# A change to a kernel

A Trainium2 kernel in Tile for eight cores. Each change is traced through the code before it is run; then its result is given, and at the end why.

## The reference

~~~python
import numpy as np
import jax
import jax.numpy as jnp
def _softmax(x, axis=-1):
    return jax.nn.softmax(x, axis=axis)
def _gelu(x):
    return jax.nn.gelu(x, approximate=True)
def _silu(x):
    return jax.nn.silu(x)
def _sigmoid(x):
    return jax.nn.sigmoid(x)
def _layernorm(x, axis=-1, eps=1e-05):
    m = jnp.mean(x, axis=axis, keepdims=True)
    v = jnp.var(x, axis=axis, keepdims=True)
    return (x - m) / jnp.sqrt(v + eps)
def _scatter_add(tgt, idx, src, axis=0):
    return tgt.at[idx].add(src)
def _segment_sum(src, seg, n):
    return jax.ops.segment_sum(src, seg, n)
kernel_name = 'mk_seq_postln_d1_jaxref_r4_ce4fcf'
def setup_float32(seed: int=0):
    np.random.seed(seed)
    _w = jnp.asarray
    def _L0_attn_setup():
        import jax, jax.numpy as jnp
        import numpy as np
        B, N, D = (2, 512, 256)
        H, FD, HD = (16, 16, 64)
        ENC = 128
        EPS = 1e-12
        RD = 4.0
        RRD = 2.0
        R2 = float(np.sqrt(2.0))
        def taylor_exp(x):
            x2 = (x[..., :, None] * x[..., None, :]).reshape(*x.shape[:-1], FD * FD) / R2
            return jnp.concatenate([jnp.ones_like(x[..., :1]), x / RRD, x2 / RD], axis=-1)
        key = jax.random.key(0)
        ks = jax.random.split(key, 7)
        s = 1.0 / np.sqrt(D)
        x = jax.random.normal(ks[0], (B, N, D), dtype=jnp.float32)
        Wq = jax.random.normal(ks[1], (H * FD, D), dtype=jnp.float32) * s
        Wk = jax.random.normal(ks[2], (H * FD, D), dtype=jnp.float32) * s
        Wv = jax.random.normal(ks[3], (H * HD, D), dtype=jnp.float32) * s
        Wk_enc = jax.random.normal(ks[4], (H * FD, D), dtype=jnp.float32) * s
        Wv_enc = jax.random.normal(ks[5], (H * HD, D), dtype=jnp.float32) * s
        Wout = jax.random.normal(ks[6], (D, H * HD), dtype=jnp.float32) * s
        return {'x': x, 'Wq': Wq, 'Wk': Wk, 'Wv': Wv, 'Wk_enc': Wk_enc, 'Wv_enc': Wv_enc, 'Wout': Wout}
    _L0_attn_in = _L0_attn_setup()
    def _L0_ffn_setup():
        import jax, jax.numpy as jnp
        import numpy as np
        E, H, I = (8, 256, 1024)
        B, S = (4, 512)
        key = jax.random.key(0)
        k0, k1, k2, k3 = jax.random.split(key, 4)
        s = 0.02
        return {'hidden_states': jax.random.normal(k0, (B, S, H), dtype=jnp.float32), 'w1': jax.random.normal(k1, (E, H, I), dtype=jnp.float32) * s, 'b1': jnp.zeros((E, I), dtype=jnp.float32), 'w2': jax.random.normal(k2, (E, I, H), dtype=jnp.float32) * s, 'b2': jnp.zeros((E, H), dtype=jnp.float32), 'wr': jax.random.normal(k3, (H, E), dtype=jnp.float32) * s, 'br': jnp.zeros((E,), dtype=jnp.float32)}
    _L0_ffn_in = _L0_ffn_setup()
    _d = {'L0_attn_x': _L0_attn_in['x'], 'L0_attn_Wq': _L0_attn_in['Wq'], 'L0_attn_Wk': _L0_attn_in['Wk'], 'L0_attn_Wv': _L0_attn_in['Wv'], 'L0_attn_Wk_enc': _L0_attn_in['Wk_enc'], 'L0_attn_Wv_enc': _L0_attn_in['Wv_enc'], 'L0_attn_Wout': _L0_attn_in['Wout'], 'L0_ffn_w1': _L0_ffn_in['w1'], 'L0_ffn_b1': _L0_ffn_in['b1'], 'L0_ffn_w2': _L0_ffn_in['w2'], 'L0_ffn_b2': _L0_ffn_in['b2'], 'L0_ffn_wr': _L0_ffn_in['wr'], 'L0_ffn_br': _L0_ffn_in['br']}
    _x0 = _d['L0_attn_x']
    _d['L0_attn_x'] = jax.random.normal(jax.random.fold_in(jax.random.key(0), 1), (8, 512, 256), dtype=_x0.dtype)
    del _x0
    return _d
def reference_float32(L0_attn_x, L0_attn_Wq, L0_attn_Wk, L0_attn_Wv, L0_attn_Wk_enc, L0_attn_Wv_enc, L0_attn_Wout, L0_ffn_w1, L0_ffn_b1, L0_ffn_w2, L0_ffn_b2, L0_ffn_wr, L0_ffn_br):
    def _L0_attn_ref(x, Wq, Wk, Wv, Wk_enc, Wv_enc, Wout):
        import jax, jax.numpy as jnp
        import numpy as np
        B, N, D = (2, 512, 256)
        H, FD, HD = (16, 16, 64)
        ENC = 128
        EPS = 1e-12
        RD = 4.0
        RRD = 2.0
        R2 = float(np.sqrt(2.0))
        def taylor_exp(x):
            x2 = (x[..., :, None] * x[..., None, :]).reshape(*x.shape[:-1], FD * FD) / R2
            return jnp.concatenate([jnp.ones_like(x[..., :1]), x / RRD, x2 / RD], axis=-1)
        b, n, _ = x.shape
        q = (x @ Wq.T).reshape(b, n, H, FD).transpose(0, 2, 1, 3)
        k = (x @ Wk.T).reshape(b, n, H, FD).transpose(0, 2, 1, 3)
        v = (x @ Wv.T).reshape(b, n, H, HD).transpose(0, 2, 1, 3)
        x_enc = x[:, :ENC]
        k_enc = (x_enc @ Wk_enc.T).reshape(b, ENC, H, FD).transpose(0, 2, 1, 3)
        v_enc = (x_enc @ Wv_enc.T).reshape(b, ENC, H, HD).transpose(0, 2, 1, 3)
        k_enc_f = taylor_exp(k_enc)
        q_f = taylor_exp(q)
        k_f = taylor_exp(k)
        A_qk = jnp.einsum('bhnd,bhmd->bhnm', q_f, k_f)
        A_qk = jnp.tril(A_qk)
        y1 = jnp.einsum('bhnm,bhme->bhne', A_qk, v)
        A_qk2 = jnp.einsum('bhnd,bhmd->bhnm', q_f, k_enc_f)
        y2 = jnp.einsum('bhnm,bhme->bhne', A_qk2, v_enc)
        k_state = k_enc_f.sum(axis=2, keepdims=True) + jnp.cumsum(k_f, axis=2)
        z = 1.0 / ((q_f * k_state).sum(axis=-1) + EPS)
        out = (y1 + y2) * z[..., None]
        out = out.transpose(0, 2, 1, 3).reshape(b, n, H * HD)
        return out @ Wout.T
    def _L0_ffn_ref(hidden_states, w1, b1, w2, b2, wr, br):
        import jax, jax.numpy as jnp
        import numpy as np
        E, H, I = (8, 256, 1024)
        B, S = (4, 512)
        b, s, h = hidden_states.shape
        x = hidden_states.reshape(-1, h)
        logits = x @ wr + br
        probs = jax.nn.softmax(logits, axis=-1)
        top_p, top_i = jax.lax.top_k(probs, 2)
        gate = top_p[:, 0] / (top_p[:, 0] + top_p[:, 1])
        top1 = top_i[:, 0]
        out = jnp.zeros_like(x)
        n_experts = w1.shape[0]
        for e in range(n_experts):
            hmid = jax.nn.gelu(x @ w1[e] + b1[e], approximate=False)
            hout = hmid @ w2[e] + b2[e]
            mask = top1 == e
            out = out + jnp.where(mask[:, None], hout * gate[:, None], 0.0)
        return out.reshape(b, s, h)
    x = L0_attn_x
    x = _layernorm(x + _L0_attn_ref(x, L0_attn_Wq, L0_attn_Wk, L0_attn_Wv, L0_attn_Wk_enc, L0_attn_Wv_enc, L0_attn_Wout), axis=-1)
    x = _layernorm(x + _L0_ffn_ref(x, L0_ffn_w1, L0_ffn_b1, L0_ffn_w2, L0_ffn_b2, L0_ffn_wr, L0_ffn_br), axis=-1)
    return x
_drawn_inputs = setup_float32
def setup_float32(seed=0):
    import zlib
    import numpy as np
    out = dict(_drawn_inputs(seed))
    spreads = {'L0_ffn_b1': (0.0, 0.409), 'L0_ffn_b2': (0.0, 0.1), 'L0_ffn_br': (0.0, 0.1)}
    factors = {}
    for name, (base, spread) in spreads.items():
        noise = np.random.default_rng([zlib.crc32(name.encode()), seed]).standard_normal(out[name].shape)
        drawn = base * np.exp(spread * noise) if base else spread * noise
        out[name] = jnp.asarray(drawn.astype(out[name].dtype))
    for name, factor in factors.items():
        out[name] = (out[name] * factor).astype(out[name].dtype)
    return out
def setup_inputs():
    return {k: jnp.asarray(v).astype(jnp.bfloat16) for k, v in setup_float32(0).items()}
def reference(**inputs):
    out = reference_float32(**{k: v.astype(jnp.float32) for k, v in inputs.items()})
    return jax.tree.map(lambda v: v.astype(jnp.bfloat16), out)
~~~

## The kernel

This version passes the check below.

~~~python
from collections import deque
import concourse.bass as bass
from concourse import mybir
from concourse.masks import make_identity
from concourse.replica_groups import PhysicalAddress, get_dma_mask_from_physical, logical_to_physical_core_id
DT = mybir.dt
AF = mybir.ActivationFunctionType
ALU = mybir.AluOpType
BF = DT.bfloat16
F32 = DT.float32
AX = mybir.AxisListType
P = 128
NT = 4
D = 256
H = 16
HD = 64
E = 8
I = 1024
def input_shard_spec():
    return {"L0_attn_x": (("core_a", "core_b", "hbm"), None, None)}
def kernel(tc, ins, outs):
    nc = tc.nc
    out = outs[0]
    from contextlib import ExitStack
    with ExitStack() as st:
        cp = st.enter_context(tc.tile_pool(name="const", bufs=1))
        wk = st.enter_context(tc.tile_pool(name="work", bufs=2))
        body(tc, nc, ins, out, cp, wk)
def body(tc, nc, ins, out, cp, wk):
    with tc.manual_schedule(engines={mybir.EngineType.PE, mybir.EngineType.Activation, mybir.EngineType.DVE}):
        with tc.tile_pool(name="psum", bufs=1, space=bass.MemoryType.PSUM) as ps:
            ctx = attention(tc, nc, ins, cp, wk, ps)
        with tc.tile_pool(name="psum2", bufs=1, space=bass.MemoryType.PSUM) as ps:
            ffn(tc, nc, out, cp, wk, ps, **ctx)
def attention(tc, nc, ins, cp, wk, ps):
    V, S, G, T = nc.vector, nc.scalar, nc.gpsimd, nc.tensor
    x_d = ins["L0_attn_x"]
    g = lambda n: ins["L0_" + n][:]
    def ct(shape, dt, name):
        return cp.tile(shape, dt, name=name)
    uid = [0]
    def psS(dt=F32, shape=None):
        uid[0] += 1
        return ps.tile(shape or [P, 1024], dt, name=f"S{uid[0]}", tag="S", bufs=2)
    def psY(dt=F32, shape=None):
        uid[0] += 1
        return ps.tile(shape or [P, 512], dt, name=f"Y{uid[0]}", tag="Y", bufs=3)
    def psM(dt=F32, shape=None):
        uid[0] += 1
        return ps.tile(shape or [P, 512], dt, name=f"M{uid[0]}", tag="M", bufs=1)
    warm = ct([P, 512], BF, "warm")
    wsc = ct([P, 8], F32, "wsc")
    def keep_warm(n, w=512):
        p_ = psY()
        for _ in range(n):
            T.matmul(p_[:, 0:w], lhsT=warm[:, 0:P], rhs=warm[:, 0:w], start=True, stop=True, skip_group_check=True)
    V.memset(warm[:], 0.0)
    hm = ct([P, 8], F32, "hm")
    V.memset(hm[:], 1.0)
    G.affine_select(hm[:], hm[:], pattern=[[-16, 8]], compare_op=ALU.is_ge, fill=0.0, base=0, channel_multiplier=1)
    G.affine_select(hm[:], hm[:], pattern=[[16, 8]], compare_op=ALU.is_ge, fill=0.0, base=15, channel_multiplier=-1)
    ident = ct([P, P], BF, "ident")
    make_identity(nc, ident[:])
    ones = ct([P, 512], BF, "ones")
    V.memset(ones[:], 1.0)
    tris = ct([P, P], BF, "tris")
    G.affine_select(tris[:], ones[:, 0:P], pattern=[[1, P]], compare_op=ALU.is_ge, fill=0.0, base=-1, channel_multiplier=-1)
    mhalf = ct([P, 1], F32, "mhalf")
    V.memset(mhalf[:], -0.5)
    iota_h = ct([P, 512], DT.float16, "iota_h")
    G.iota(iota_h[:], pattern=[[1, 512]], base=1, channel_multiplier=0, allow_small_or_imprecise_dtypes=True)
    iota8 = ct([P, E], F32, "iota8")
    S.activation(wsc[:], warm[:, 0:8], AF.Gelu)
    xT = ct([P, 2, 512], BF, "xT")
    wqT = ct([P, 2, D], BF, "wqT")
    wkT = ct([P, 2, D], BF, "wkT")
    wkeT = ct([P, 2, D], BF, "wkeT")
    wvT = ct([P, 2, 1024], BF, "wvT")
    wveT = ct([P, 2, 1024], BF, "wveT")
    WO = ct([P, 8, 272], BF, "WO")
    for d_, s_ in ((xT, x_d[0]), (wqT, g("attn_Wq")), (wkT, g("attn_Wk")), (wkeT, g("attn_Wk_enc")),
                   (wveT, g("attn_Wv_enc")), (wvT, g("attn_Wv")), (WO[:, :, 0:256], g("attn_Wout"))):
        nc.sync.dma_start_transpose(out=d_[:, :, :], in_=s_)
    wo = ct([P, 2, 1024], BF, "wo")
    nc.sync.dma_start(out=wo[:], in_=g("attn_Wout").rearrange("(t p) d -> p t d", p=P))
    w1 = [ct([P, 2, I], BF, f"w1_{e}") for e in range(E)]
    w2 = [ct([P, 8, D], BF, f"w2_{e}") for e in range(E)]
    for e in range(E):
        nc.sync.dma_start(out=w1[e][:], in_=g("ffn_w1")[e].rearrange("(k p) i -> p k i", p=P))
        nc.sync.dma_start(out=w2[e][:], in_=g("ffn_w2")[e].rearrange("(k p) d -> p k d", p=P))
    wr = ct([P, 2, E], BF, "wr")
    nc.scalar.dma_start(out=wr[:], in_=g("ffn_wr").rearrange("(t p) e -> p t e", p=P))
    br_p = ct([P, E], BF, "br_p")
    G.memset(br_p[:], 0.0)
    nc.scalar.dma_start(out=br_p[0:1, :], in_=g("ffn_br").rearrange("(o e) -> o e", o=1))
    b1_p = ct([P, I], BF, "b1_p")
    G.memset(b1_p[:], 0.0)
    nc.scalar.dma_start(out=b1_p[0:E, :], in_=g("ffn_b1"))
    b2_r = ct([P, E, D], BF, "b2_r")
    G.memset(b2_r[:], 0.0)
    nc.scalar.dma_start(out=b2_r[0:1, :, :], in_=g("ffn_b2").rearrange("(o e) d -> o e d", o=1))
    keep_warm(7)
    qf = ct([P, 2, 512], BF, "qf")
    kT = ct([P, 2, 512], BF, "kT")
    keT = ct([P, 2, P], BF, "keT")
    qm = [wk.tile([P, 8, 512], BF, name=f"qm{t}", tag="big") for t in range(2)]
    def proj_qk(w_, t, n_):
        p_ = psY()
        for dk in range(2):
            T.matmul(p_[:, 0:n_], lhsT=w_[:, dk, t * P:(t + 1) * P], rhs=xT[:, dk, 0:n_], start=dk == 0, stop=dk == 1)
        return p_[:, 0:n_]
    def mask_q(t):
        for h in range(8):
            V.tensor_scalar(qm[t][:, h, :], qf[:, t, :], hm[:, h:h + 1], None, ALU.mult)
    qp = [proj_qk(wqT, t, 512) for t in range(2)]
    V.tensor_copy(qf[:, 0, :], qp[0])
    S.copy(qf[:, 1, :], qp[1])
    mask_q(0)
    for t in range(2):
        S.copy(kT[:, t, :], proj_qk(wkT, t, 512))
    for t in range(2):
        S.copy(keT[:, t, :], proj_qk(wkeT, t, P))
    V.tensor_scalar(iota8[:], iota_h[:, 0:E], -1.0, None, ALU.add)
    vt = [ct([P, H, 65], BF, f"v{m}") for m in range(5)]
    for m in range(5):
        G.memset(vt[m][:, :, 64:65], 1.0)
    def v_half(m, hf):
        def f():
            p_ = psY()
            w_, tt = (wveT, 0) if m == 0 else (wvT, m - 1)
            for dk in range(2):
                T.matmul(p_[:], lhsT=xT[:, dk, tt * P:(tt + 1) * P], rhs=w_[:, dk, hf * 512:(hf + 1) * 512],
                         start=dk == 0, stop=dk == 1)
            S.copy(vt[m][:, 8 * hf:8 * hf + 8, 0:64], p_[:].rearrange("p (h e) -> p h e", e=64))
        return f
    every = ct([P, 8, NT, D], BF, "every")
    G.memset(every[:], 0.0)
    IW = ct([P, 2, 264], BF, "IW")
    lc = ct([P, 2, E], F32, "lc")
    def wout_prep():
        p_ = psM()
        for k in range(8):
            for dk in range(2):
                T.matmul(p_[:, k * E:(k + 1) * E], lhsT=wo[:, dk, k * P:(k + 1) * P], rhs=wr[:, dk, :], start=dk == 0, stop=dk == 1)
        for dk in range(2):
            T.matmul(p_[:, 64:72], lhsT=ones[:, 0:P], rhs=wr[:, dk, :], start=dk == 0, stop=dk == 1)
        T.matmul(p_[:, 72:80], lhsT=ones[:, 0:P], rhs=br_p[:], start=True, stop=True)
        V.tensor_copy(WO[:, :, 256:264], p_[:, 0:64].rearrange("p (k e) -> p k e", e=E))
        V.tensor_copy(lc[:], p_[:, 64:80].rearrange("p (k e) -> p k e", e=E))
    G.memset(IW[:], 0.0)
    for dk in range(2):
        G.tensor_copy(IW[:, dk, dk * P:(dk + 1) * P], ident[:])
        G.tensor_copy(IW[:, dk, 256:264], wr[:, dk, :])
    b1T = ct([P, 8, E], F32, "b1T")
    def b1_prep():
        p_ = psM()
        for m in range(8):
            T.matmul(p_[:, m * E:(m + 1) * E], lhsT=b1_p[:, m * P:(m + 1) * P], rhs=ident[:, 0:E], start=True, stop=True)
        V.tensor_copy(b1T[:], p_[:, 0:64].rearrange("p (k e) -> p k e", e=E))
    yn = [wk.tile([P, 1024], BF, name=f"yn{j}", tag="yn", bufs=2) for j in range(NT)]
    x1 = ct([P, NT, D], F32, "x1")
    x1b = ct([P, NT, D], BF, "x1b")
    oh = ct([P, NT, 2, E], BF, "oh")
    gate = ct([P, NT], F32, "gate")
    dl = ct([P, NT], F32, "dl")
    ORDER = (1, 2, 3, 0)
    fill = deque()
    Atiles, R, N = {}, {}, {}
    NA = 14
    def do_fill(budget):
        while fill and budget > 0:
            c_, f_ = fill.popleft()
            if f_ is not None:
                f_()
            budget -= c_
    def score_unit(j, t, m):
        s_ = psS()
        k_ = keT[:, t, :] if m == 0 else kT[:, t, (m - 1) * P:m * P]
        for q_ in range(2):
            T.matmul(s_[:, q_ * 512:(q_ + 1) * 512], lhsT=k_, rhs=qm[t][:, 4 * q_:4 * q_ + 4, j * P:(j + 1) * P],
                     start=True, stop=True)
        uid[0] += 1
        a_ = wk.tile([P, 8, P], BF, name=f"A{uid[0]}", tag="A", bufs=NA)
        S.activation(a_[:], s_[:].rearrange("p (h n) -> p h n", n=P), AF.Square, bias=1.0, scale=0.25)
        V.tensor_scalar(a_[:], a_[:], 1.0, None, ALU.add)
        if m == j + 1:
            G.affine_select(a_[:], a_[:], pattern=[[0, 8], [1, P]], compare_op=ALU.is_ge, fill=0.0, base=0, channel_multiplier=-1)
        Atiles[(j, t, m)] = a_
    def av_group(j, t, half):
        y_ = psY()
        yv = y_[:, 0:260].rearrange("p (h e) -> p h e", e=65)
        h0 = t * 8 + half * 4
        def head(i_):
            def f():
                for m in range(j + 2):
                    T.matmul(yv[:, i_, :], lhsT=Atiles[(j, t, m)][:, half * 4 + i_, :], rhs=vt[m][:, h0 + i_, :],
                             start=m == 0, stop=m == j + 1, skip_group_check=True)
            return f
        for i_ in range(4):
            fill.append((30 * (j + 2), head(i_)))
        def norm():
            z_ = wk.tile([P, 4], F32, name=f"z{j}_{t}_{half}", tag="z", bufs=4)
            V.tensor_scalar(z_[:], yv[:, :, 64], 2e-12, None, ALU.add)
            V.reciprocal(z_[:], z_[:])
            V.tensor_tensor(yn[j][:, h0 * 64:(h0 + 4) * 64].rearrange("p (h e) -> p h e", e=64), yv[:, :, 0:64],
                            z_[:].unsqueeze(2).broadcast_to([P, 4, 64]), ALU.mult)
        fill.append((0, norm))
    def post(j):
        yT = wk.tile([P, 8, P], BF, name=f"yT{j}", tag="yT", bufs=2)
        def tr():
            t_ = psM(BF, [P, 1024])
            for k in range(8):
                T.transpose(t_[:, k * P:(k + 1) * P], yn[j][:, k * P:(k + 1) * P], ident[:])
            S.copy(yT[:], t_[:].rearrange("p (a b) -> p a b", b=P))
        fill.append((450, tr))
        def proj():
            r_ = psM()
            for dk in range(2):
                T.matmul(r_[:, 0:264], lhsT=xT[:, dk, j * P:(j + 1) * P], rhs=IW[:, dk, :], start=dk == 0, stop=False)
            for k in range(8):
                T.matmul(r_[:, 0:264], lhsT=yT[:, k, :], rhs=WO[:, k, 0:264], start=False, stop=k == 7)
            st_ = wk.tile([P, 6], F32, name=f"st{j}", tag="st", bufs=2)
            mv = wk.tile([P, 2], F32, name=f"mv{j}", tag="mv", bufs=2)
            rs = wk.tile([P, 1], F32, name=f"rs{j}", tag="rs", bufs=2)
            V.bn_stats(st_[:], r_[:, 0:256])
            V.bn_aggr(mv[:], st_[:])
            V.tensor_scalar(rs[:], mv[:, 1:2], 1e-5, None, ALU.add)
            G.tensor_tensor(rs[:], rs[:], mhalf[:], ALU.pow)
            lg = wk.tile([P, E], F32, name=f"lg{j}", tag="lg", bufs=2)
            l2 = wk.tile([P, E], F32, name=f"l2{j}", tag="l2", bufs=2)
            V.tensor_scalar(l2[:], lc[:, 0, :], mv[:, 0:1], None, ALU.mult)
            V.tensor_tensor(lg[:], r_[:, 256:264], l2[:], ALU.subtract)
            R[j] = (r_, mv, rs, lg)
        fill.append((1350, proj))
        def route():
            r_, mv, rs, lg = R[j]
            nm = N[j] = wk.tile([P, 1], F32, name=f"nm{j}", tag="nm", bufs=2)
            mx = wk.tile([P, 8], F32, name=f"mx{j}", tag="mx", bufs=2)
            mi = wk.tile([P, 8], DT.uint32, name=f"mi{j}", tag="mi", bufs=2)
            ef = wk.tile([P, 1], F32, name=f"ef{j}", tag="ef", bufs=2)
            V.scalar_tensor_tensor(lg[:], lg[:], rs[:, 0:1], lc[:, 1, :], ALU.mult, ALU.add)
            V.scalar_tensor_tensor(nm[:], mv[:, 0:1], -1.0, rs[:], ALU.mult, ALU.mult)
            V.max(mx[:], lg[:])
            V.max_index(mi[:], mx[:], lg[:])
            V.tensor_copy(ef[:], mi[:, 0:1])
            V.tensor_scalar(oh[:, j, 0, :], iota8[:], ef[:, 0:1], None, ALU.is_equal)
            V.tensor_scalar(oh[:, j, 1, :], iota8[:], ef[:, 0:1], None, ALU.is_gt)
            S.activation(x1b[:, j, :], r_[:, 0:256], AF.Identity, scale=rs[:, 0:1], bias=nm[:, 0:1])
            V.tensor_tensor(dl[:, j:j + 1], mx[:, 0:1], mx[:, 1:2], ALU.subtract)
        def late():
            r_, mv, rs, lg = R[j]
            V.tensor_scalar(x1[:, j, :], r_[:, 0:256], mv[:, 0:1], rs[:, 0:1], ALU.subtract, ALU.mult)
        def late_act():
            r_, mv, rs, lg = R[j]
            S.activation(x1[:, j, :], r_[:, 0:256], AF.Identity, scale=rs[:, 0:1], bias=N[j][:, 0:1])
        if j != ORDER[-1]:
            fill.append((600, None))
        fill.append((0, route))
        fill.append((0, late if j != ORDER[-1] else late_act))
    for m, hf in ((0, 0), (1, 0), (2, 0), (0, 1), (1, 1), (2, 1)):
        fill.append((530, v_half(m, hf)))
    first = True
    for j in ORDER:
        for t in range(2):
            for m in [*range(1, j + 2), 0]:
                score_unit(j, t, m)
                if first:
                    first = False
                    mask_q(1)
                do_fill(800)
            for half in range(2):
                av_group(j, t, half)
            if j == ORDER[0] and t == 0:
                fill.append((300, wout_prep))
                fill.append((300, b1_prep))
            if j == ORDER[0]:
                for hf in range(2):
                    fill.append((530, v_half(3 + t, hf)))
        post(j)
    do_fill(1e9)
    keep_warm(8)
    rk = psY()
    cn = psY()
    T.matmul(rk[:, 0:32], lhsT=ones[:, 0:P], rhs=warm[:, 0:32], start=True, stop=False, skip_group_check=True)
    for jj in range(NT):
        j = ORDER[jj]
        for k in range(jj + 1, NT):
            T.matmul(rk[:, ORDER[k] * E:(ORDER[k] + 1) * E], lhsT=ones[:, 0:P], rhs=oh[:, j, 0, :], start=False,
                     stop=False, skip_group_check=True)
        T.matmul(cn[:, 0:16], lhsT=ones[:, 0:P], rhs=oh[:, j, :, :], start=jj == 0, stop=jj == NT - 1)
        T.matmul(rk[:, j * E:(j + 1) * E], lhsT=tris[:], rhs=oh[:, j, 0, :], start=False, stop=jj == NT - 1,
                 skip_group_check=True)
    meta = ct([1, 16], DT.int32, "meta")
    cnf = ct([P, 8], F32, "cnf")
    val = ct([P, NT, E], F32, "val")
    V.tensor_scalar(meta[:, 0:8], cn[0:1, 0:8], 1.0, None, ALU.max)
    V.tensor_copy(meta[:, 8:16], cn[0:1, 8:16])
    V.scalar_tensor_tensor(val[:], rk[:, 0:32].rearrange("p (j e) -> p j e", e=E), 1.0, oh[:, :, 0, :], ALU.add, ALU.mult)
    V.tensor_copy(cnf[:], cn[:, 8:16])
    return dict(x1=x1, x1b=x1b, oh=oh, gate=gate, dl=dl, val=val, cnf=cnf, meta=meta, iota_h=iota_h,
                ident=ident, ones=ones, warm=warm, w1=w1, w2=w2, b1T=b1T, b2_r=b2_r, mhalf=mhalf, every=every, NA=NA)
def ffn(tc, nc, out, cp, wk, ps, x1, x1b, oh, gate, dl, val, cnf, meta, iota_h, ident, ones, warm, w1, w2, b1T,
        b2_r, mhalf, every, NA):
    V, S, G, T = nc.vector, nc.scalar, nc.gpsimd, nc.tensor
    uid = [0]
    def ct(shape, dt, name):
        return cp.tile(shape, dt, name=name)
    def psU(dt=F32, shape=None):
        uid[0] += 1
        return ps.tile(shape or [P, 512], dt, name=f"U{uid[0]}", tag="U", bufs=4)
    def psX():
        uid[0] += 1
        return ps.tile([P, 2, 512], F32, name=f"X{uid[0]}", tag="X", bufs=1)
    def psD(dt=F32, shape=None):
        uid[0] += 1
        return ps.tile(shape or [P, 512], dt, name=f"D{uid[0]}", tag="D", bufs=2)
    def counts(eng):
        key = str(eng.engine)[-4:].replace(".", "_")
        cs = [eng.alloc_register(f"cs{i_}_{key}") for i_ in range(3)]
        for r_, v_ in zip(cs, (1, 512, 2)):
            eng.reg_mov(r_, v_)
        r = [eng.alloc_register(f"cnt{i_}_{key}") for i_ in range(E)]
        eng.load(r, meta[0:1, 0:E])
        return cs, r
    def shapes(eng, cs, r, base, pair):
        one, w_, two = cs
        d2 = (w_, two) if pair else (one, one)
        sh = [eng.shape_register(base + e) for e in range(E)]
        for h_ in range(2):
            eng.move_shape(sh[4 * h_:4 * h_ + 4], [[(one, r[4 * h_ + e]), d2, (one, one), (one, one)] for e in range(4)])
        return sh
    cs_v, r_v = counts(V)
    sh_v1 = shapes(V, cs_v, r_v, 0, False)
    cs_p, r_p = counts(T)
    sh_pe = shapes(T, cs_p, r_p, 0, False)
    cs_a, r_a = counts(S)
    sh_a = shapes(S, cs_a, r_a, 0, False)
    def at(shape, name):
        return wk.tile(shape, BF, name=name, tag="A", bufs=NA)
    xes, hts, pes = {}, {}, {}
    pt2 = [at([P, 2, 512], f"PT{s}") for s in range(2)]
    PT = [pt2[s // 2][:, s % 2] for s in range(NT)]
    ysT = ct([P, 2, 1024], BF, "ysT")
    yes = [at([P, 2, 512], f"ye{i_}") for i_ in range(2)]
    pm2 = [at([P, 2, 512], f"Pm{j}") for j in range(2)]
    Pm = [pm2[j // 2][:, j % 2] for j in range(NT)]
    for y_ in yes:
        G.memset(y_[:], 0.0)
    sl8 = ct([P, NT, E], F32, "sl8")
    slot = ct([P, NT], F32, "slot")
    gt = ct([P, NT], F32, "gt")
    def pbuild(e):
        pe_ = wk.tile([P, NT, 512], BF, name=f"pe{e}", tag="pe", bufs=2)
        for j in range(NT):
            V.tensor_scalar(pe_[:, j, :].shape_from_register(sh_v1[e]), iota_h[:].shape_from_register(sh_v1[e]),
                            val[:, j, e:e + 1], None, ALU.is_equal)
        pes[e] = pe_
    def disp(e):
        s_ = psX()
        for k in range(2):
            for j in range(NT):
                T.matmul(s_[:, k, :].shape_from_register(sh_pe[e]), lhsT=x1b[:, j, k * P:(k + 1) * P],
                         rhs=pes[e][:, j, :].shape_from_register(sh_pe[e]), start=j == 0, stop=j == NT - 1)
        xe = wk.tile([P, 2, 512], BF, name=f"xe{e}", tag="xe", bufs=2)
        V.tensor_copy(xe[:].shape_from_register(sh_v2[e]), s_[:].shape_from_register(sh_v2[e]))
        xes[e] = xe
    def up(e, ms):
        if e not in hts:
            hts[e] = wk.tile([P, 8, 512], BF, name=f"ht{e}", tag="big", bufs=2)
        for m in ms:
            s_ = psU()
            o_ = s_[:]
            for k in range(2):
                T.matmul(o_.shape_from_register(sh_pe[e]), lhsT=w1[e][:, k, m * P:(m + 1) * P],
                         rhs=xes[e][:, k, :].shape_from_register(sh_pe[e]), start=k == 0, stop=k == 1)
            S.activation(hts[e][:, m, :].shape_from_register(sh_a[e]), o_.shape_from_register(sh_a[e]), AF.Gelu,
                         bias=b1T[:, m, e:e + 1])
    def down(e):
        ye = yes[e % 2]
        for m2 in range(2):
            p_ = psD()
            o_ = p_[:].shape_from_register(sh_pe[e])
            T.matmul(o_, lhsT=b2_r[:, e, m2 * P:(m2 + 1) * P], rhs=ones[:].shape_from_register(sh_pe[e]), start=True, stop=False)
            for k in range(8):
                T.matmul(o_, lhsT=w2[e][:, k, m2 * P:(m2 + 1) * P], rhs=hts[e][:, k, :].shape_from_register(sh_pe[e]),
                         start=False, stop=k == 7)
            V.tensor_copy(ye[:, m2, :].shape_from_register(sh_v1[e]), p_[:].shape_from_register(sh_v1[e]))
        V.tensor_copy(ysT[:, :, bass.ds(o_dve[e], 512)], ye[:])
    def slots():
        V.tensor_tensor(sl8[:], oh[:, :, 0, :], cnf[:].unsqueeze(1).broadcast_to([P, NT, E]), ALU.mult)
        V.tensor_tensor(sl8[:], sl8[:], val[:], ALU.add)
        V.tensor_reduce(slot[:], sl8[:], AX.X, ALU.add)
        for j in range(NT):
            V.tensor_scalar(Pm[j], iota_h[:], slot[:, j:j + 1], None, ALU.is_equal)
        S.activation(gt[:], dl[:], AF.Tanh, scale=0.5)
        V.tensor_scalar(gate[:], gt[:], 0.5, 0.5, ALU.mult, ALU.add)
    def pt_build(s):
        t_ = psD(BF, [P, 1024])
        for j in range(NT):
            T.transpose(t_[:, j * P:(j + 1) * P], Pm[j][:, s * P:(s + 1) * P], ident[:])
        V.tensor_copy(PT[s], t_[:, 0:512])
    pbuild(0)
    sh_v2 = shapes(V, cs_v, r_v, E, True)
    disp(0)
    pbuild(1)
    ro = [V.alloc_register(f"off{i_}") for i_ in range(E)]
    V.load(ro, meta[0:1, E:2 * E])
    o_dve = [V.snap(x_, min_val=0, max_val=512) for x_ in ro]
    for e in range(E):
        up(e, range(0, 4))
        if e + 1 < E:
            disp(e + 1)
        up(e, range(4, 8))
        if e + 2 < E:
            pbuild(e + 2)
        if e == 0:
            slots()
        if 2 <= e < 2 + NT:
            pt_build(e - 2)
        if e:
            down(e - 1)
    down(E - 1)
    ys = at([P, NT, D], "ys")
    for h_ in range(2):
        t_ = psD(BF, [P, 1024])
        for s in range(2):
            for dk in range(2):
                T.transpose(t_[:, s * 256 + dk * P:s * 256 + (dk + 1) * P], ysT[:, dk, (2 * h_ + s) * P:(2 * h_ + s + 1) * P], ident[:])
        (V.tensor_copy if h_ == 0 else S.copy)(ys[:, 2 * h_:2 * h_ + 2, :], t_[:, 0:512].rearrange("p (s d) -> p s d", d=D))
    mine = [at([P, D], f"mine{j}") for j in range(NT)]
    pst = []
    for j in range(NT):
        p_ = psU()
        for s in range(NT):
            T.matmul(p_[:, 0:256], lhsT=PT[s][:, j * P:(j + 1) * P], rhs=ys[:, s, :], start=s == 0, stop=s == NT - 1)
        pst.append(p_)
    x2s, mvs, rss = {}, {}, {}
    def ln_a(j):
        x2 = x2s[j] = wk.tile([P, D], F32, name=f"x2{j}", tag="x2", bufs=2)
        st_ = wk.tile([P, 6], F32, name=f"st2{j}", tag="st", bufs=2)
        mv = mvs[j] = wk.tile([P, 2], F32, name=f"mv2{j}", tag="mv", bufs=2)
        rs = rss[j] = wk.tile([P, 1], F32, name=f"rs2{j}", tag="rs", bufs=2)
        V.scalar_tensor_tensor(x2[:], pst[j][:, 0:256], gate[:, j:j + 1], x1[:, j, :], ALU.mult, ALU.add)
        V.bn_stats(st_[:], x2[:])
        V.bn_aggr(mv[:], st_[:])
        V.tensor_scalar(rs[:], mv[:, 1:2], 1e-5, None, ALU.add)
        G.tensor_tensor(rs[:], rs[:], mhalf[:], ALU.pow)
    def ln_b(j):
        V.tensor_scalar(mine[j][:], x2s[j][:], mvs[j][:, 0:1], rss[j][:, 0:1], ALU.subtract, ALU.mult)
    ln_a(0)
    for j in range(1, NT):
        ln_a(j)
        ln_b(j - 1)
    ln_b(NT - 1)
    gather(tc, nc, out, mine, every)
def gather(tc, nc, out, mine, every):
    def engines(src, dst):
        mask = get_dma_mask_from_physical(src, dst)
        return mask, bin(mask).count("1")
    with tc.collective(replica_groups=[list(range(8))], shared_outs=[every[:]], sems=NT) as cc:
        for arm in tc.SwitchCoreId([mybir.EngineType.Pool]):
            rank = arm.logical % 8
            base = arm.logical - rank
            phys = [logical_to_physical_core_id(base + r, arm.node_id_4) for r in range(8)]
            root = PhysicalAddress.from_phys(phys[0], node_id=arm.node_id_4)
            if not rank:
                cc.wait_entry_barrier(synchronizes=[])
            for j in range(NT):
                if rank:
                    cc.remote_dma(every[:, rank, j, :], mine[j][:], remote_sem=cc.sems[j], pid=root.pnc,
                                  routing_id=root.rid, dma_engine_mask=engines(phys[rank], phys[0])[0])
                else:
                    cc.wait_inc(cc.sems[j], sum(engines(phys[r], phys[0])[1] for r in range(1, 8)),
                                acquire=[every[:, 1:8, j, :]])
    for j in range(NT):
        nc.scalar.dma_start(out=out[0, j * P:(j + 1) * P, :], in_=mine[j][:])
        nc.sync.dma_start(out=out[1:8, j * P:(j + 1) * P, :].rearrange("r p d -> p r d"), in_=every[:, 1:8, j, :])
~~~

## The check

Each version is built for the chip and then run in the instruction-level simulator with its race detector on. The run must end, and the outputs must be finite and agree with the reference within bounds. A version can fail by a data race, a semaphore race, a deadlock, NaN or inf, wrong values, a read of memory that it has not written, or a refusal by the build. The simulator fills memory that was never written with NaN and refuses most reads of bytes that still belong to an earlier tile. Tile gives a tile its slot at its first write; tiles of one tag take their slots in the order in which the code first writes them, while other ready work may be reordered; a deadlock over slots is found when the kernel is built.

## Change 1, to the kernel above

~~~diff
--- before.py
+++ after.py
@@ -196,15 +196,14 @@
                     T.matmul(yv[:, i_, :], lhsT=Atiles[(j, t, m)][:, half * 4 + i_, :], rhs=vt[m][:, h0 + i_, :],
                              start=m == 0, stop=m == j + 1, skip_group_check=True)
             return f
-        for i_ in range(4):
-            fill.append((30 * (j + 2), head(i_)))
+        items = [(33 * (j + 2), head(i_)) for i_ in range(4)]
         def norm():
             z_ = wk.tile([P, 4], F32, name=f"z{j}_{t}_{half}", tag="z", bufs=4)
             V.tensor_scalar(z_[:], yv[:, :, 64], 2e-12, None, ALU.add)
             V.reciprocal(z_[:], z_[:])
             V.tensor_tensor(yn[j][:, h0 * 64:(h0 + 4) * 64].rearrange("p (h e) -> p h e", e=64), yv[:, :, 0:64],
                             z_[:].unsqueeze(2).broadcast_to([P, 4, 64]), ALU.mult)
-        fill.append((0, norm))
+        return items + [(0, norm)]
     def post(j):
         yT = wk.tile([P, 8, P], BF, name=f"yT{j}", tag="yT", bufs=2)
         def tr():
@@ -212,7 +211,6 @@
             for k in range(8):
                 T.transpose(t_[:, k * P:(k + 1) * P], yn[j][:, k * P:(k + 1) * P], ident[:])
             S.copy(yT[:], t_[:].rearrange("p (a b) -> p a b", b=P))
-        fill.append((450, tr))
         def proj():
             r_ = psM()
             for dk in range(2):
@@ -231,7 +229,6 @@
             V.tensor_scalar(l2[:], lc[:, 0, :], mv[:, 0:1], None, ALU.mult)
             V.tensor_tensor(lg[:], r_[:, 256:264], l2[:], ALU.subtract)
             R[j] = (r_, mv, rs, lg)
-        fill.append((1350, proj))
         def route():
             r_, mv, rs, lg = R[j]
             nm = N[j] = wk.tile([P, 1], F32, name=f"nm{j}", tag="nm", bufs=2)
@@ -253,30 +250,42 @@
         def late_act():
             r_, mv, rs, lg = R[j]
             S.activation(x1[:, j, :], r_[:, 0:256], AF.Identity, scale=rs[:, 0:1], bias=N[j][:, 0:1])
-        if j != ORDER[-1]:
-            fill.append((600, None))
-        fill.append((0, route))
-        fill.append((0, late if j != ORDER[-1] else late_act))
+        return [(530, tr)], [(1350, proj)], [(0, route), (0, late if j != ORDER[-1] else late_act)]
     for m, hf in ((0, 0), (1, 0), (2, 0), (0, 1), (1, 1), (2, 1)):
         fill.append((530, v_half(m, hf)))
-    first = True
+    n_unit = 0
+    ready, later = [], deque()
     for j in ORDER:
         for t in range(2):
-            for m in [*range(1, j + 2), 0]:
+            for m in [j + 1, *range(1, j + 1), 0]:
                 score_unit(j, t, m)
-                if first:
-                    first = False
+                if n_unit == 0:
                     mask_q(1)
-                do_fill(800)
-            for half in range(2):
-                av_group(j, t, half)
-            if j == ORDER[0] and t == 0:
+                n_unit += 1
+                if n_unit > 3:
+                    do_fill(850)
+                for group in ready:
+                    fill.extend(group)
+                    if later:
+                        fill.extend(later.popleft())
+                ready = []
+            ready = [av_group(j, t, half) for half in range(2)]
+            if (j, t) == (ORDER[0], 0):
                 fill.append((300, wout_prep))
                 fill.append((300, b1_prep))
             if j == ORDER[0]:
                 for hf in range(2):
                     fill.append((530, v_half(3 + t, hf)))
-        post(j)
+        if j != ORDER[-1]:
+            later.extend(post(j))
+    for group in ready:
+        fill.extend(group)
+        if later:
+            fill.extend(later.popleft())
+    for stage in later:
+        fill.extend(stage)
+    for stage in post(ORDER[-1]):
+        fill.extend(stage)
     do_fill(1e9)
     keep_warm(8)
     rk = psY()
~~~

### Trace

1. The diff, hunk by hunk.
 - `av_group`: the four `head` items cost `33 * (j + 2)` instead of `30 * (j + 2)`. They and `norm` are returned as a list instead of being appended to `fill`. PSUM tag "Y", tag "A" and `yn[j]` are involved.
 - `post`: `tr`, `proj` and `route`/`late` are returned as three stage lists. `tr` costs 530, and the `(600, None)` spacer is gone. PSUM tag "M", `yT`, `x1b`, `oh` and `x1` are involved.
 - Main loop: m now starts with `j + 1`. Filling starts at the fourth unit with budget 850. Groups wait in `ready` and post stages wait in `later`; both are merged after the next unit. A tail flushes the rest.

2. Head costs change only which fill items land between units. The bodies, operands and PSUM column ranges are the same: `y_[:, 0:260]` is 1040 bytes and fits a 2 KiB bank. Costs are never read by the chip.

3. Does the new m order break an accumulation? `head` still loops `range(j + 2)` with `start=m == 0` and `stop=m == j + 1`, and it finds tiles by key. For j=1 the score order is 2, 1, 0, and all three keys exist before any head of that group enters `fill`. The `affine_select` test `m == j + 1` still hits the diagonal tile. This closes.

4. The queue by hand, first trips. Six `v_half` items of 530 are queued.
 - Units 1 to 3 are (1,0) with m=2,1,0. `n_unit > 3` is false, so nothing is filled; `mask_q(1)` runs after unit 1.
 - Then `ready` = [g(1,0,0), g(1,0,1)], and `wout_prep`, `b1_prep` and two `v_half(3, ·)` are appended.
 - Unit 4 pops two `v_half` (850, 320, -210), then appends both groups. `later` is empty.
 - Units 5 and 6 pop two each, so vt[0], vt[1] and vt[2] are complete.
 - Then `ready` = [g(1,1,0), g(1,1,1)], `v_half(4, 0)` and `v_half(4, 1)` are appended, and `later` = [tr1, proj1, route1].

5. Can a head read V before it is written? At unit 7 `wout_prep`, `b1_prep` and `v_half(3, 0)` pop. At unit 8 `v_half(3, 1)` and the four heads of g(1,0,0) pop. `v_half(4, ·)` pops at units 9 and 10. The j=2 heads need vt[3] and the j=3 heads need vt[4]; both are earlier in the same FIFO. `WO[:, :, 256:264]` and `lc` are also written before proj1. This closes.

6. Merging after unit 7. The line is `for group in ready:` with `fill.extend(group)` and, inside the same loop body, `if later:` followed by `fill.extend(later.popleft())`.
 - First pass: g(1,1,0), then the first stage of `later`, tr1.
 - Second pass: g(1,1,1), then proj1.
 - `later` keeps route1.
 The order in `fill` is therefore g(1,1,0), tr1, g(1,1,1), proj1.

7. Does tr1 need g(1,1,1)? `norm` writes `yn[j][:, h0 * 64:(h0 + 4) * 64]` with `h0 = t * 8 + half * 4`.
 - g(1,0,0): h0=0, columns 0:256.
 - g(1,0,1): h0=4, columns 256:512.
 - g(1,1,0): h0=8, columns 512:768.
 - g(1,1,1): h0=12, columns 768:1024.
 `tr` runs `for k in range(8)` on `yn[j][:, k * P:(k + 1) * P]`, so k=6 and k=7 read columns 768:1024. Those bytes belong to the norm of g(1,1,1), which stands behind tr1 in `fill`.

8. Could dependency tracking or engine order put the norm first? The dependencies follow the traced order, so the later norm becomes a write after tr1's read. PE and DVE are also in `manual_schedule`, so their code order is kept. By hand, unit 10 pops `v_half(4, 1)` and the four heads of g(1,1,0). Unit 11 pops norm(1,1,0), tr1 (530) and the four heads of g(1,1,1) at 99 each. Unit 12 pops norm(1,1,1) and proj1. The transposes of k=6 and k=7 are issued before norm(1,1,1) on every schedule.

9. What lies in those bytes? `yn` has its own tag with two slots. yn[1] is the first `yn` tile written, because `ORDER` starts with 1, so no earlier `yn` tile filled its slot. No memset covers `yn`. Columns 768:1024 are unwritten at tr1. The read covers 128 partitions by 256 bf16 columns. PE transposes them into `t_`, `S.copy` puts them in `yT`, and proj1 uses `yT[:, 6, :]` and `yT[:, 7, :]`. Unless the run stops first, fill NaN would run on into `r_`, `x1b` and the output.

10. A middle trip. post(2) enters `later` after (2,1). After unit 15 the merge gives g(2,1,0), tr2, g(2,1,1), proj2: the same fault on yn[2], in the second fresh slot. After the first unit of j=0, tr3 precedes g(3,1,1). There yn[3] reuses the slot of yn[1], so columns 768:1024 belong to another tile. Only the last j, flushed after all of `ready`, is in the right order.

11. Does a slot cycle stop the build earlier? The "A" tag has 14 slots. Tile 15 needs a free slot, such as that of tile 1, whose last heads pop by unit 9. Tiles 7 to 10, of (2,0), are released by unit 14, and tiles 11 to 14 by unit 17, ahead of tiles 21 to 28. This closes.

12. "M" has one slot. The order `wout_prep`, `b1_prep`, tr1, proj1, route1 with late1, tr2 keeps each reader before the next first write: route1 enters with the (2,0) groups, ahead of tr2. "Y" tiles are first written in fill order and read by their norm before three further tiles. No cycle shows here. yn[3] waits for the last use of yn[1], norm(1,1,1) at unit 12, which is earlier in the code.

13. Weighing. No cycle and no illegal operand is found, and the dependencies order every access. The certain fault is tr1 reading 256 never-written columns of yn[1]. It comes first, ahead of the foreign bytes at tr3; NaN downstream would be its consequence. The forecast is a read of unwritten memory.

Verdict before the run: it reads memory that it has not written, or goes out of bounds (chance of passing: 3 in 100).

### Result

The version produced NaN or inf.

~~~text
concourse.bass_interp.WorkerFailure: Worker process crashed during simulation: 1 (exit code 1), 2 (exit code 1), 3 (exit code 1), 4 (exit code 1), 5 (exit code 1), 6 (exit code 1), 7 (exit code 1), 8 (exit code 1)
Worker 1 raised bass_rust.NonfiniteError: M48_466 has 32768 nan elements, 25%
(The other workers' errors are in this exception's `raised`, and on stderr.)
~~~

## Trying a fix

Steps 6 to 9 found it. `M48_466` is the `t_` of tr1: recounting `uid` to unit 11 gives 48. Its 32768 NaN elements are 128 by 256, a quarter of 128 by 1024: columns 768:1024 of yn[1], before norm(1,1,1). Steps 6 and 10 show the repeats for j=2 and 3.

~~~diff
--- before.py
+++ after.py
@@ -255,5 +255,5 @@
         fill.append((530, v_half(m, hf)))
     n_unit = 0
-    ready, later = [], deque()
+    ready, later, after = [], deque(), []
     for j in ORDER:
         for t in range(2):
@@ -270,4 +270,6 @@
                         fill.extend(later.popleft())
                 ready = []
+                later.extend(after)
+                after = []
             ready = [av_group(j, t, half) for half in range(2)]
             if (j, t) == (ORDER[0], 0):
@@ -278,5 +280,5 @@
                     fill.append((530, v_half(3 + t, hf)))
         if j != ORDER[-1]:
-            later.extend(post(j))
+            after = post(j)
     for group in ready:
         fill.extend(group)
~~~

Stages of `post(j)` now enter `later` only after both groups of (j,1) stand in `fill`; tr1 follows g(2,0,0). The delay could close a slot cycle. By count, tr1 pops at unit 12 and tr2 at 21, before norms 3 and 0 first write yn[3] and yn[0] at 21 and 28. Route1 precedes tr2, route2 precedes tr3, and "A" tiles 1 to 14 are released before tiles 15 to 28. No cycle appears, so a pass is likely. Chance of passing: 91 in 100.

The patched version passed the check.

The run confirms that the order fault is gone and that no slot cycle or second fault stops the build or the simulation; the patched version was not run on a chip. The patch cures the fault. It gives up placing a stage of `post(j)` between the two groups of (j,1); stages still interleave with the next j's groups. In the cause, "Steps 6 and 10 show the repeats" is false: step 6 has j=1 alone, step 10 has both repeats.

## Why change 1 failed

Dependencies follow the order in which the code issues the accesses: a reader traced before its writer gets no wait for it. The original kernel was protected because it appended both groups of (j,1) to `fill` before `post(j)` appended anything.

A chip would be harmed too (not run): tr1 would transpose stale bytes for heads 12 to 15, and `proj` would feed them into the logits and `x1`.

The trace in hindsight. The forecast named the right fault but not the reported class: the verdict and step 13 forecast a read of unwritten memory, while the run reported NaN, which step 13 had put down as a consequence. Steps 6 to 8 decided it, and they hold. The message shows the read as NaN in the transpose output, the first place where the bytes arrive. The result agrees with step 8 that tracking would not put the norm first. The further places in step 10, tr2 on `yn[2]` and tr3 on the reused slot, were not reached by the failing run. The patched version has neither, since `after` delays every such `post`.

To carry over. When deferred work is merged from two queues in a software-scheduled kernel, write out the merged order and check that each stage follows every group whose slice of the shared tile it reads, the last slice included.
